# A change to a kernel

A Trainium2 kernel in raw Bass for eight cores. Each change is traced through the code before it is run; then its result is given, and at the end why.

## The inputs

From the reference program:

~~~python
kernel_name = 'mk_decoder_postln_d2_seqx_r8_3af2d2'
~~~

The reference program's inputs, by name, type and shape, before any split over the cores:

~~~text
x: float32 [32, 64, 128]
ctx_1024: float32 [32, 64, 128]
mask_BxS2_ik0: int32 [32, 64]
L0_attn_Wk: float32 [128, 128]
L0_attn_Wq: float32 [128, 128]
L0_attn_Wv: float32 [128, 128]
L0_attn_Wo: float32 [128, 128]
L0_attn_bo: float32 [128]
L0_xattn_Wq: float32 [128, 128]
L0_xattn_Wk: float32 [128, 128]
L0_xattn_Wv: float32 [128, 128]
L0_xattn_Wo: float32 [128, 128]
L0_xattn_bo: float32 [128]
L0_ffn_Wg: float32 [128, 8]
L0_ffn_W1: float32 [8, 128, 256]
L0_ffn_W2: float32 [8, 256, 128]
L1_attn_Wq: float32 [128, 128]
L1_attn_bq: float32 [128]
L1_attn_Wk: float32 [128, 128]
L1_attn_bk: float32 [128]
L1_attn_Wv: float32 [128, 128]
L1_attn_bv: float32 [128]
L1_attn_Wg: float32 [128, 128]
L1_attn_bg: float32 [128]
L1_attn_gamma: float32 [16]
L1_xattn_Wq1: float32 [16, 128, 8]
L1_xattn_bq1: float32 [16, 8]
L1_xattn_Wk1: float32 [16, 128, 8]
L1_xattn_bk1: float32 [16, 8]
L1_xattn_Wv1: float32 [16, 128, 8]
L1_xattn_bv1: float32 [16, 8]
L1_xattn_Wo1: float32 [128, 128]
L1_xattn_bo1: float32 [128]
L1_xattn_Wq2: float32 [16, 128, 8]
L1_xattn_bq2: float32 [16, 8]
L1_xattn_Wk2: float32 [16, 128, 8]
L1_xattn_bk2: float32 [16, 8]
L1_xattn_Wv2: float32 [16, 128, 8]
L1_xattn_bv2: float32 [16, 8]
L1_xattn_Wo2: float32 [128, 128]
L1_xattn_bo2: float32 [128]
L1_ffn_gate_w1: float32 [128, 128]
L1_ffn_gate_b1: float32 [128]
L1_ffn_gate_w2: float32 [8, 128]
L1_ffn_gate_b2: float32 [8]
L1_ffn_W1: float32 [512, 128]
L1_ffn_b1: float32 [512]
L1_ffn_W2: float32 [128, 512]
L1_ffn_b2: float32 [128]
L1_ffn_TW1: float32 [8, 512, 128]
L1_ffn_Tb1: float32 [8, 512]
L1_ffn_TW2: float32 [8, 128, 512]
L1_ffn_Tb2: float32 [8, 128]
~~~

## The kernel

This version passes the check below. Parts that the changes do not touch are left out, as marked.

~~~python
from contextlib import ExitStack
import numpy as np
import concourse.bass as bass
from concourse import mybir
ALU = mybir.AluOpType
ACT = mybir.ActivationFunctionType
AX = mybir.AxisListType
F32 = mybir.dt.float32
BF16 = mybir.dt.bfloat16
I32 = mybir.dt.int32
U32 = mybir.dt.uint32
CORES = 8
B, SEQ, D, H = 32, 64, 128, 16
HD = D // H
GB = 2
GT = GB * SEQ
TT = GT // 128
PAIR = 1
STREAMS = 2
# ... lines 20 to 22 left out
FT = HID1 // 128
# ... lines 24 to 27 left out
MINUS = -1e30
MASKED = ("a0", "c0", "s1")
CAUSAL = ("a0", "s1")
CROSS = ("c0", "c1")
ROUTE_STEPS = 6
# ... lines 33 to 39 stand in the diff
ROWS = {"bo_a": 128, "bo_c0": 128, "bg_r": 128, "bo_c1": 128, "b2": 128, "bv_r": 128, "bv_s": 128,
        "bv_c": 128, "gb2": 8}
def places(widths):
    at, out = 0, {}
    for name, w in widths.items():
        out[name] = (at, at + w)
        at += w
    return out, at
# ... lines 48 to 78 left out
def work(stage):
    s, l, b = stage
    before = {"c0": ("xt", "a0", 0), "m0": ("xt", "c0", 0), "r1": ("xt", "m0", 0), "s1": ("xt", "r1", 0),
              "c1": ("oproj", "s1", 0), "f1": ("xt", "c1", 0)}
    src = [before[l]] if l in before else []
    on = lambda *names: [(n, l, i) for n, i in names]
# ... lines 85 to 157 left out
    if s == "mb":
        return [("PE", 50, [], on(("g1", 0)), "M", None), ("DVE", 300, [0], [], None, "M")]
    if s == "gen1":
        return [("PE", 1830, [], on(("gcol", 0)) + (on(("u", b // 2 - 1)) if b > 1 else []), "ST"[b % 2], None), ("DVE", 600, [0], [], None, "ST"[b % 2])]
    if s == "gen2":
        return [("PE", 1830, [], on(("gcol", 0)) + (on(("out", b // 2 - 1)) if b > 1 else []), "ST"[b % 2], None), ("DVE", 600, [0], [], None, "ST"[b % 2])]
    if s == "u":
        return [("PE", 870, [], on(("gen1", 2 * b), ("gen1", 2 * b + 1)), "Y", None), ("DVE", 600, [0], on(("mb", 0)), None, "Y")]
# ... lines 166 to 170 left out
    return [("PE", 1400, [], on(("act", b), ("gen2", 2 * b), ("gen2", 2 * b + 1)), "M", None), ("DVE", 200, [0], [("xb", "c1", 0)], None, "M")]
HOP = {"PE": 250, "DVE": 130, "ACT": 200, "Pool": 0, "SP": 0}
LAG = 4000
AHEAD = 0.112
# ... lines 175 to 180 stand in the diff
    after = {}
    for stage in STAGES:
        for i, (_, _, own, first, _, _) in enumerate(steps[stage]):
            for j in own:
                after.setdefault((stage, j), []).append((stage, i))
            for f in first:
                for j in range(len(steps[f])):
                    after.setdefault((f, j), []).append((stage, i))
    path = {}
    def rest(op):
        if op not in path:
            path[op] = steps[op[0]][op[1]][1] + max((rest(o) + HOP[steps[op[0]][op[1]][0]] for o in after.get(op, [])), default=0)
        return path[op]
    ended, bank, free = {}, {}, dict.fromkeys(engines, 0.0)
    todo = [(w, stage, i) for w in range(STREAMS) for stage in STAGES for i in range(len(steps[stage]))]
    started = []
    while todo:
        best = None
        for w, stage, i in todo:
            engine, ns, own, first, take, give = steps[stage][i]
            waits = [(stage, j) for j in own] + [(f, j) for f in first for j in range(len(steps[f]))]
# ... lines 202 to 208 stand in the diff
            rank = (at - AHEAD * gain, -gain)
            if best is None or rank < best[0]:
                best = rank, (w, stage, i), at
        _, op, at = best
        w, stage, i = op
        engine, ns, own, first, take, give = steps[stage][i]
        ended[op] = free[engine] = at + ns
        if take:
            bank[w, take] = (at, None)
        if give:
            bank[w, give] = (at, at + ns)
        started.append((at, engine, w, stage))
# ... lines 221 to 224 left out
        for at, engine, w, stage in sorted(started, key=lambda x: x[0]):
# ... lines 226 to 284 left out
        for stage in stages:
# ... lines 286 to 298 left out
def decoder_kernel(nc, x, xT, ctxT, mask, squares, consts, consts1, cols, rows, moe_g, moe_w1, moe_w2,
                   gw2r, ff_w1, ff_w2, ff_tw1, ff_tw2, ff_tb1, ff_tb2, out):
    c_at, c_n = places(CONSTS)
# ... lines 302 to 304 left out
    x_d = x.rearrange("(g w k tt p) d -> g w k p tt d", w=STREAMS, k=PAIR, tt=TT, p=128)
    xT_d = xT.rearrange("d (g w k t) -> g w k d t", w=STREAMS, k=PAIR, t=GT)
    ctxT_d = ctxT.rearrange("d (g w k t) -> g w k d t", w=STREAMS, k=PAIR, t=GT)
    mask_d = mask.rearrange("(g w k b) s -> g w k (b s)", w=STREAMS, k=PAIR, b=GB)
    out_d = out.rearrange("(g w k tt p) d -> g w k p tt d", w=STREAMS, k=PAIR, tt=TT, p=128)
    with ExitStack() as ctx:
        def sb(name, shape, dt=F32):
            return ctx.enter_context(nc.sbuf_tensor(name, shape, dt))
# ... lines 313 to 319 stand in the diff
        wg_sb = sb("wg_sb", [128, E0])
        w1_sb = sb("w1_sb", [128, E0, HID0])
        w2_sb = sb("w2_sb", [128, 2 * E0, D])
        gw2_sb = sb("gw2_sb", [128, 2, 128])
        base1 = sb("base1", [128, HID1])
        base2 = sb("base2", [128, HID1])
        tw1_sb = sb("tw1_sb", [128, 4, 2, HID1])
        tw2_sb = sb("tw2_sb", [128, 4, 2, HID1])
        tb1_sb = sb("tb1_sb", [128, FT, E1])
        tb2_sb = sb("tb2_sb", [128, 2, D])
# ... lines 330 to 336 stand in the diff
            return sq[:, SQUARES.index(name), :]
        def C(name):
            a, b = c_at[name]
            return con[:, a:b]
        def C1(name):
            a, b = c1_at[name]
            return con1[:, a:b]
        def V(name, p0=0, p1=128):
            a, b = v_at[name]
            return col[p0:p1, a:b]
        decay = C1("diff")
        def R(name, p0=0, p1=128, n=128):
            a, _ = r_at[name]
            return row[p0:p1, a:a + n]
        ident = C("ident")
# ... lines 352 to 354 left out
        def stream(tag, number):
# ... lines 356 to 358 left out
            s.sem = {k: semaphore(f"{tag}_{k}") for k in s.tally.total}
            s.bank = {k: ctx.enter_context(nc.psum_tensor(f"{tag}_{k}", [128, 512], F32)) for k in "MSTY"}
            s.own = [group(f"{tag}{k}") for k in range(PAIR)]
            return s
        def group(tag):
# ... lines 364 to 406 left out
            u.r = u.xb
# ... lines 408 to 415 left out
            u.gdiag = u.ctxT[:, :].rearrange("p (n b k) -> p n b k", n=2, b=GB)
            u.mW1 = [PT, u.mW1b[:, :]]
            u.zz = K.rearrange("p (e n) -> p e n", n=HID1)
# ... lines 419 to 429 stand in the diff
        zeroed_b = semaphore("zeroed_b")
        zeroed_t = semaphore("zeroed_t")
        tiny = sb("tiny", [128, 1])
        gexp = semaphore("gexp")
        nsig = semaphore("nsig")
# ... lines 435 to 441 stand in the diff
        class Counts:
            def __init__(self):
                self.seen = {}
            def at(self, s, name, count):
                if count is None or self.seen.get((s.tag, name), 0) >= count:
# ... lines 447 to 449 left out
            def done(self, s, name, stage):
                return self.at(s, name, s.tally.after(name, stage))
            def step(self, s, name, stage, left):
                return self.at(s, name, s.tally.after(name, stage) - left)
            def before(self, s, name, stage):
                return self.at(s, name, s.tally.previous(name, stage))
            def same_kind(self, s, name, stage, lag):
                other = s.tally.same_kind(stage, lag)
                return other and self.at(s, name, s.tally.after(name, other))
        def program(eng, emit):
            emit(0, Counts())
        block = ctx.enter_context(nc.Block())
# ... lines 462 to 489 stand in the diff
            def source(s, l, k):
                u = s.own[k]
                return {"a0": u.xinT, "c1": u.hT}.get(l, u.xT)
            def wait_source(s, l, k, w):
                if l == "a0":
                    if due := w.done(s, f"loaded_xT{k}", ("load", "in", 0, k)):
                        pe.wait_ge(s.sem[f"loaded_xT{k}"], due.count)
                else:
                    before = {"c0": ("xt", "a0", 0, k), "m0": ("xt", "c0", 0, k), "r1": ("xt", "m0", 0, k),
                              "s1": ("xt", "r1", 0, k), "c1": ("oproj", "s1", 0, k), "f1": ("xt", "c1", 0, k)}[l]
                    if due := w.done(s, "free_M", before):
                        pe.wait_ge(s.sem["free_M"], due.count)
            def emit(t, w):
                for who, stage in order["PE"]:
                    s = streams[who]
                    name, l, b, k = stage
                    u = s.own[k]
                    M, S, T, Y = (s.bank[m] for m in "MSTY")
                    X = source(s, l, k)
# ... lines 509 to 515 stand in the diff
                        mq = mm(M[:, 0:GT], W(l + "q"), X[:, :], start=True, stop=True)
                        if l == "r1":
                            if due := w.before(s, "free_T", stage):
                                pe.wait_ge(s.sem["free_T"], due.count)
                            mm(T[:, 0:GT], wrot[:, 0, :], X[:, :], start=True, stop=True)
                            mm(M[:, GT:2 * GT], W(l + "k"), X[:, :], start=True, stop=True).then_inc(s.sem["full_M"], 1)
                            mm(T[:, GT:2 * GT], wrot[:, 1, :], X[:, :], start=True, stop=True).then_inc(s.sem["full_T"], 1)
                        else:
                            mq.then_inc(s.sem["full_M"], 1)
                            if l not in CROSS:
                                if due := w.before(s, "free_T", stage):
                                    pe.wait_ge(s.sem["free_T"], due.count)
                                mm(T[:, 0:GT], W(l + "k"), X[:, :], start=True, stop=True).then_inc(s.sem["full_T"], 1)
                    elif name in ("projv", "kv"):
# ... lines 530 to 540 stand in the diff
                                pe.wait_ge(s.sem["free_T"], due.count)
                            mm(T[:, 0:GT], W(l + "k"), vX[:, :], start=True, stop=True).then_inc(s.sem["full_T"], 1)
                        if due := w.before(s, "free_Y", stage):
                            pe.wait_ge(s.sem["free_Y"], due.count)
                        for q in range(GB):
                            for j2 in range(2):
                                last = mm(Y[64 * j2:64 * j2 + 64, 64 * q:64 * q + 64], vX[:, 64 * q:64 * q + 64],
# ... lines 548 to 554 stand in the diff
                        for t in range(TT):
                            last = mm(M[:, 128 * t:128 * t + 128], X[:, 128 * t:128 * t + 128], W("r1g"), start=True, stop=True)
                        last.then_inc(s.sem["full_M"], 1)
                    elif name == "qk":
                        if l != "r1":
                            if due := w.done(s, "free_M", ("proj", l, 0, k)):
                                pe.wait_ge(s.sem["free_M"], due.count)
                            keys = "kv" if l in CROSS else "proj"
# ... lines 563 to 568 left out
                                pe.wait_ge(s.sem["blocks_q"], due.count)
                        if due := w.before(s, "free_S", stage):
# ... lines 571 to 577 stand in the diff
                            mm(S[:, :], ident_b[:, :], u.mbias[:, b, :].unsqueeze(1).to_broadcast([128, 8, SEQ]), start=True, stop=False)
                        for qh in range(2):
                            last = mm(S[:, 256 * qh:256 * qh + 256].rearrange("p (j k) -> p j k", k=SEQ), u.Q[:, 2 * b + qh, :, :].rearrange("p g q -> p (g q)"),
                                      (u.Kc if l in CROSS else u.K)[:, :, b, :], start=l not in MASKED, stop=l not in MASKED or qh == 1)
                        last.then_inc(s.sem["full_S"], 1)
                    elif name == "tp":
                        if l == "a0":
                            pe.wait_ge(loadedc, 16)
# ... lines 586 to 589 left out
                        for n in range(4):
                            last = nc.tensor.transpose(T[:, 128 * n:128 * n + 128], u.P[:, b % 2, 128 * n:128 * n + 128], ident)
                        last.then_inc(s.sem["full_T"], 1)
                    elif name == "pv":
# ... lines 594 to 600 left out
                        for part in range(1 if l == "r1" else 2):
                            c0 = 64 * part
# ... lines 603 to 611 left out
                    elif name == "oproj":
# ... lines 613 to 617 left out
                        if l == "s1":
                            last = mm(M[:, 0:GT], W("s1o"), u.yT[:, :], start=True, stop=True)
                        for t in range(0 if l == "s1" else TT):
                            part = slice(128 * t, 128 * t + 128)
                            if l == "r1":
                                last = nc.tensor.transpose(M[:, part], u.yT[:, part], ident)
                            else:
                                last = mm(M[:, part], u.yT[:, part], W(l + "o"), start=True, stop=True)
                        last.then_inc(s.sem["full_M"], 1)
                    elif name == "xt":
# ... lines 628 to 630 left out
                            pe.wait_ge(s.sem["free_M"], due.count)
                        for t in range(TT):
# ... lines 633 to 638 stand in the diff
                        for t in range(TT):
                            last = mm(M[:, E0 * t:E0 * t + E0], X[:, 128 * t:128 * t + 128], wg_sb[:, :], start=True, stop=True)
# ... lines 641 to 646 stand in the diff
                        for n in range(2):
                            last = mm(s.bank[bank][:, GT * n:GT * n + GT], w1_sb[:, b, 128 * n:128 * n + 128], X[:, :], start=True, stop=True)
                        last.then_inc(s.sem["full_" + bank], 1)
# ... lines 650 to 655 stand in the diff
                            pe.wait_ge(s.sem["free_" + bank], due.count)
                        for t in range(TT):
                            for n in range(2):
                                last = mm(s.bank[bank][:, 128 * t:128 * t + 128], u.hid[:, b % 2, GT * n + 128 * t:GT * n + 128 * t + 128],
# ... lines 660 to 665 stand in the diff
                        mm(M[:, 0:GT], W("f1g"), X[:, :], start=True, stop=True).then_inc(s.sem["full_M"], 1)
                    elif name == "gcol":
# ... lines 668 to 671 left out
                        for n in range(2):
                            last = mm(M[:, GB * n:GB * n + GB], gw2_sb[:, n, :], u.hm[:, :], start=True, stop=True)
                        last.then_inc(s.sem["full_M"], 1)
                    elif name == "mb":
                        if due := w.before(s, "free_M", stage):
                            pe.wait_ge(s.sem["free_M"], due.count)
                        for b in range(GB):
                            last = mm(M[:, E1 * b:E1 * b + E1], u.hm[:, b:b + 1].to_broadcast([128, 128]), gw2_sb[:, :, :].rearrange("p n (e r) -> p (n e) r", r=32)[:, :, 0],
# ... lines 680 to 691 left out
                    elif name == "u":
# ... lines 693 to 697 left out
                        for n in range(2):
                            q = 2 * b + n
                            for f in range(FT):
                                at = 128 * f + SEQ * n
                                last = mm(Y[:, at:at + SEQ], u.mW1[n][:, 128 * f:128 * f + 128], X[:, SEQ * q:SEQ * q + SEQ], start=True, stop=True)
                        last.then_inc(s.sem["full_Y"], 1)
                    elif name == "out":
# ... lines 705 to 711 left out
                        for n in range(2):
                            q = 2 * b + n
                            o = M[64 * n:64 * n + 64, 0:D]
                            for f in range(FT):
                                mm(o, u.zz[:, b, 128 * f + 64 * n:128 * f + 64 * n + 64], u.mW2[:, n, 128 * f:128 * f + 128], start=(f == 0), stop=False)
# ... lines 717 to 723 stand in the diff
            fn = nc.scalar.activation
            def emit(t, w):
                for who, stage in order["ACT"]:
                    s = streams[who]
                    name, l, b, k = stage
                    u = s.own[k]
                    M, S, T, Y = (s.bank[m] for m in "MSTY")
                    if name == "prep" and who == 0 and b == 0:
                        act.wait_ge(loadedp, LOADEDP)
                        fn(dtmp[:, 0, :], V("gamma"), ACT.Exp, scale=-1.0).then_inc(gexp, 1)
                    elif name == "prep" and who == 0:
                        act.wait_ge(nsig, 3)
                        for j in range(4):
                            dst = decay.rearrange("p (a j k) -> p a j k", a=2, j=4)[:, :, j, :]
                            last = fn(dst, dst, ACT.Exp, scale=dtmp[:, 2, j:j + 1])
# ... lines 739 to 757 left out
                    elif name == "gate":
                        if due := w.done(s, "free_M", stage):
                            act.wait_ge(s.sem["free_M"], due.count)
                        fn(u.gate[:, :, :], u.gz[:, :, :], ACT.Tanh, scale=0.5).then_inc(s.sem["gtanh"], 1)
                    elif name == "qk" and l != "r1":
# ... lines 763 to 765 left out
                        fn(P, P, ACT.Exp, scale=SCALE).then_inc(s.sem["p"], 1)
                    elif name == "tp":
# ... lines 768 to 774 left out
                        fn(o, i, ACT.Copy).then_inc(s.sem["free_T"], 1)
                    elif name == "pv" and l == "r1":
                        if due := w.done(s, "full_Y", ("pv", l, b, k)):
                            act.wait_ge(s.sem["full_Y"], due.count)
                        fn(u.yT[:, SEQ * b:SEQ * b + SEQ], Y[:, 0:SEQ], ACT.Copy).then_inc(s.sem["free_Y"], 1)
                    elif name == "oproj" and l == "s1":
                        if due := w.done(s, "full_M", stage):
                            act.wait_ge(s.sem["full_M"], due.count)
                        fn(u.hT[:, :], M[:, 0:GT], ACT.Identity, bias=V("bo_s")).then_inc(s.sem["free_M"], 1)
                    elif name == "xt":
                        if due := w.done(s, "full_M", stage):
                            act.wait_ge(s.sem["full_M"], due.count)
                        fn(u.xT[:, :], M[:, 0:GT], ACT.Copy).then_inc(s.sem["free_M"], 1)
                    elif name == "logit":
                        if due := w.done(s, "free_M", stage):
                            act.wait_ge(s.sem["free_M"], due.count)
                        fn(u.lg[:, :, :], u.lg[:, :, :], ACT.Exp).then_inc(s.sem["lexp"], 1)
                    elif name == "w1":
# ... lines 793 to 797 left out
                        fn(u.hr[:, b % 2, :], s.bank[bank][:, 0:2 * GT], ACT.Relu).then_inc(s.sem["free_" + bank], 1)
                    elif name == "g1":
                        if due := w.done(s, "full_M", stage):
                            act.wait_ge(s.sem["full_M"], due.count)
                        fn(u.gh[:, :], M[:, 0:GT], ACT.Relu, bias=V("gb1")).then_inc(s.sem["free_M"], 1)
                    elif name == "gelu":
                        if due := w.done(s, "free_Y", ("u", l, b, k)):
                            act.wait_ge(s.sem["free_Y"], due.count)
                        fn(u.zz[:, b, :], u.z[:, b, :], ACT.Square).then_inc(s.sem["zsq"], 1)
                    elif name == "act":
                        if due := w.done(s, "zcub", ("gelu", l, b, k)):
                            act.wait_ge(s.sem["zcub"], due.count)
                        fn(u.zz[:, b, :], u.zz[:, b, :], ACT.Tanh, scale=8 * GELU_A * GELU_C).then_inc(s.sem["tanh"], 1)
                    elif name == "store":
# ... lines 812 to 827 stand in the diff
                for k in range(PAIR):
                    act.wait_ge(s.sem[f"stored{k}"], 16 * STEPS)
        @block.vector
        def _(dve):
# ... lines 832 to 835 left out
            def emit(t, w):
                for who, stage in order["DVE"]:
                    s = streams[who]
                    name, l, b, k = stage
                    u = s.own[k]
                    M, S, T, Y = (s.bank[m] for m in "MSTY")
                    P = u.P[:, b % 2, :]
                    def values():
                        if due := w.done(s, "full_Y", stage):
                            dve.wait_ge(s.sem["full_Y"], due.count)
                        for j2 in range(2):
                            p = slice(64 * j2, 64 * j2 + 64)
                            i = Y[p, 0:GT].rearrange("p (m a d) -> p m a d", a=2, d=HD)
# ... lines 849 to 854 stand in the diff
                                    last = tt(o[:, :, jp, :].rearrange("p (b g) d -> p b g d", b=GB),
                                              i[:, :, jp, :].rearrange("p (b g) d -> p b g d", b=GB),
# ... lines 857 to 860 left out
                    if name == "prep" and who == 0 and b == 0:
                        dve.wait_ge(loadedp, LOADEDP)
# ... lines 863 to 876 left out
                    elif name == "prep" and who == 0:
# ... lines 878 to 880 left out
                    elif name == "mask":
# ... lines 882 to 885 left out
                    elif name in ("proj", "kv"):
                        blocks = (u.K if name == "proj" else u.Kc)[:, :, :, :].rearrange("p j b k -> p j (b k)")
# ... lines 888 to 895 stand in the diff
                            sin = C1("sin").unsqueeze(1).to_broadcast([128, GB, SEQ])
                            if due := w.done(s, "full_T", stage):
# ... lines 898 to 912 left out
                            tt(blocks, each(u.rt1[:, 1, :]), own, ALU.mult).then_inc(s.sem["blocks_k"], 1)
# ... lines 914 to 916 left out
                        if l == "c0":
                            if due := w.done(s, "km", ("mask", "in", 0, k)):
# ... lines 919 to 921 left out
                        if l == "c0":
                            tt(blocks, each(T[:, 0:GT]), u.km[:, :, :], ALU.mult).then_inc(s.sem["free_T"], 1)
                        elif l == "a0":
                            tt(blocks, each(T[:, 0:GT]), own, ALU.mult).then_inc(s.sem["free_T"], 1)
                        else:
                            stt(out=blocks, in0=each(T[:, 0:GT]), scalar=V("bk_" + l[0]), in1=own, op0=ALU.add, op1=ALU.mult)\
                                .then_inc(s.sem["free_T"], 1)
                        if name == "kv":
                            values()
# ... lines 931 to 936 stand in the diff
                           R("bg_r").unsqueeze(1).to_broadcast([128, TT, D]), ALU.add).then_inc(s.sem["free_M"], 1)
                    elif name == "gated":
# ... lines 939 to 942 left out
                    elif name == "qk":
# ... lines 944 to 949 left out
                        if l == "r1":
                            tt(P, S[:, :], decay, ALU.mult).then_inc(s.sem["free_S"], 1)
                            continue
                        v.tensor_reduce(mx, S[:, :].rearrange(rows8, k=SEQ), AX.X, ALU.max).then_inc(s.sem["rowmax"], 1)
# ... lines 954 to 957 left out
                    elif name == "pv" and l != "r1":
                        if due := w.done(s, "full_Y", ("pv", l, b, k)):
                            dve.wait_ge(s.sem["full_Y"], due.count)
                        v.reciprocal(u.rz[:, b % 2, :], Y[:, SEQ:2 * SEQ]).then_inc(s.sem["recip"], 1)
# ... lines 962 to 965 left out
                    elif name == "oproj" and l != "s1":
# ... lines 967 to 979 left out
                        else:
                            if due := w.done(s, "xb", ("xb", {"a0": "in", "c0": "a0", "c1": "r1"}[l], 0, k)):
                                dve.wait_ge(s.sem["xb"], due.count)
                            tt(u.r[:, :, :], new, u.xb[:, :, :], ALU.add).then_inc(s.sem["free_M"], 1)
# ... lines 984 to 1019 left out
                    elif name == "logit":
# ... lines 1021 to 1026 left out
                        tt(u.lg[:, :, :], i, u.lmx[:, :].unsqueeze(2).to_broadcast([128, TT, E0]), ALU.subtract).then_inc(s.sem["free_M"], 1)
# ... lines 1028 to 1068 left out
                    elif name == "g1":
                        if due := w.done(s, "free_M", stage):
                            dve.wait_ge(s.sem["free_M"], due.count)
                        v.tensor_reduce(u.hm[:, :], u.gh[:, :].rearrange("p (b k) -> p b k", k=SEQ), AX.X, ALU.add).then_inc(s.sem["hmean"], 1)
                    elif name == "gcol":
                        if due := w.done(s, "full_M", stage):
                            dve.wait_ge(s.sem["full_M"], due.count)
                        for n in range(2):
                            last = ts(u.gcol[:, n, :], M[:, GB * n:GB * n + GB], 1.0 / SEQ, V("gb2")[:, n:n + 1], ALU.mult, ALU.add)
                        last.then_inc(s.sem["free_M"], 1)
                        if due := w.done(s, "free_M", stage):
                            dve.wait_ge(s.sem["free_M"], due.count)
                        tt(u.gdiag[:, :, :, :].rearrange("p n b k -> p (n b) k"), C1("id32").unsqueeze(1).to_broadcast([128, 2 * GB, 32]),
# ... lines 1082 to 1087 stand in the diff
                            in1=R("gb2", n=E1).unsqueeze(1).to_broadcast([128, GB, E1]), op0=ALU.mult, op1=ALU.add).then_inc(s.sem["free_M"], 1)
                        if due := w.done(s, "free_M", stage):
                            dve.wait_ge(s.sem["free_M"], due.count)
                        for f in range(FT):
                            last = tt(u.gtb[:, f, :, :], u.gall[:, :, :], tb1_sb[:, f, :].unsqueeze(1).to_broadcast([128, GB, E1]), ALU.mult)
# ... lines 1093 to 1098 left out
                        stt(out=u.mb[:, :, :], in0=u.gall2[:, :].rearrange("p (f b) -> p f b", b=GB), scalar=0.5,
                            in1=b1h[:, :].unsqueeze(2).to_broadcast([128, FT, GB]), op0=ALU.mult, op1=ALU.add).then_inc(s.sem["mb"], 1)
                    elif name == "gen1":
# ... lines 1102 to 1112 stand in the diff
                            dve.wait_ge(s.sem["full_Y"], due.count)
                        if due := w.done(s, "mb", ("mb", l, 0, k)):
                            dve.wait_ge(s.sem["mb"], due.count)
                        stt(out=u.z[:, b, :].rearrange("p (a k) -> p a k", k=SEQ), in0=Y[:, :].rearrange("p (a k) -> p a k", k=SEQ), scalar=0.5,
                            in1=u.mb[:, :, :].rearrange("p f b -> p (f b)").unsqueeze(2).to_broadcast([128, 2 * FT, SEQ]),
# ... lines 1118 to 1129 left out
                    elif name == "out":
                        if due := w.done(s, "full_M", stage):
                            dve.wait_ge(s.sem["full_M"], due.count)
                        if due := w.done(s, "xb", ("xb", "c1", 0, k)):
                            dve.wait_ge(s.sem["xb"], due.count)
                        tt(u.r[:, b, :], M[:, 0:D], u.xb[:, b, :], ALU.add).then_inc(s.sem["free_M"], 1)
# ... lines 1136 to 1139 left out
            dve.wait_ge(loadedc, 16)
# ... lines 1141 to 1143 left out
        def _(pool):
            tt = nc.gpsimd.tensor_tensor
            def emit(t, w):
                for who, stage in order["Pool"]:
                    s = streams[who]
                    name, l, b, k = stage
                    u = s.own[k]
                    if name == "xb":
                        if l == "in":
                            if due := w.done(s, f"loaded_x{k}", ("load", "in", 0, k)):
                                pool.wait_ge(s.sem[f"loaded_x{k}"], due.count)
                        else:
# ... lines 1156 to 1161 stand in the diff
                        if due := w.done(s, "keep", stage):
                            pool.wait_ge(s.sem["keep"], due.count)
                        heads = [128, 4, GT]
                        tt(u.km[:, :, :], u.keep.unsqueeze(1).to_broadcast(heads), C("jmask").unsqueeze(2).to_broadcast(heads), ALU.mult)\
# ... lines 1166 to 1170 left out
                    elif name == "ln1":
                        if due := w.done(s, "vareps", stage):
                            pool.wait_ge(s.sem["vareps"], due.count)
                        tt(u.rstd[:, :], u.ve[:, :], C("neghalf"), ALU.pow).then_inc(s.sem["rstd"], 1)
# ... lines 1175 to 1181 left out
            for s in streams:
                for u in s.own:
# ... lines 1184 to 1190 stand in the diff
    f = lambda a: np.ascontiguousarray(np.asarray(a))
    def parity(w):
        return w.reshape(w.shape[:-1] + (H // 2, 2, HD)).swapaxes(-3, -2).reshape(w.shape)
    heads = lambda w: np.asarray(w).transpose(1, 0, 2).reshape(D, D)
    T = lambda name: np.asarray(i[name]).T
    sq = {"a0q": T("L0_attn_Wq"), "a0k": T("L0_attn_Wk"), "a0v": parity(T("L0_attn_Wv")), "a0o": T("L0_attn_Wo"),
# ... lines 1197 to 1204 left out
    k = np.arange(SEQ)[None, None, None, :]
    full = np.zeros((128, 2, 4, SEQ), np.float32)
    ones = np.zeros((128, 2, 2, 2, HD), np.float32)
# ... lines 1208 to 1210 left out
    con = {"ident": np.eye(128), "causal": (full + np.where(k <= q, 0.0, MINUS)).reshape(128, 512),
# ... lines 1212 to 1215 left out
    con1 = {"cos": np.cos(ang), "sin": np.sin(ang), "diff": (full + np.maximum(q - k, 0)).reshape(128, 512),
# ... lines 1217 to 1220 left out
    col = {"bq_r": c("L1_attn_bq"), "bk_r": c("L1_attn_bk"), "bqp_r": c("L1_attn_bq")[p ^ 1], "bkp_r": c("L1_attn_bk")[p ^ 1],
# ... lines 1222 to 1225 left out
    row = {"bo_a": r("L0_attn_bo"), "bo_c0": r("L0_xattn_bo"), "bg_r": r("L1_attn_bg"), "bo_c1": r("L1_xattn_bo2"),
# ... lines 1227 to 1256 left out
~~~

## The check

Each version is built for the chip and then run in the instruction-level simulator with its race detector on. The run must end, and the outputs must be finite and agree with the reference within bounds. A version can fail by a data race, a semaphore race, a deadlock, NaN or inf, wrong values, a read of memory that it has not written, or a refusal by the build. The simulator fills memory that was never written with NaN and refuses most reads of bytes that still belong to an earlier tile. The race detector takes semaphore waits and drains, with what follows from them, as order. Queue order serves between TensorE's matmuls and transposes, except in the row-tile case below; on another engine it does not order a compute instruction's write after an earlier compute instruction's read, whatever the distance. It also counts as data races, when nothing orders them, two engines on one PSUM bank and 32-partition quadrant, reads included; two matmuls from different row tiles of one tiling mode into one bank and quadrant; and two Pool instructions in which different Q7 cores both read or both write the same 16 partitions, the cores being counted from each operand's start partition. A wait on an engine's compute instruction covers its earlier compute instructions. Most reads of SBUF or PSUM bytes last written under another tensor's name are refused, padding included.

## Change 1, to the kernel above

~~~diff
--- before.py
+++ after.py
@@ -33,7 +33,7 @@
 SQUARES = ["a0q", "a0k", "a0v", "a0o", "c0q", "c0k", "c0v", "c0o", "r1q", "r1k", "r1v", "r1g",
            "s1q", "s1k", "s1v", "s1o", "c1q", "c1k", "c1v", "c1o", "f1g"]
 N_SQ0 = 8
-CONSTS = {"ident": 128, "causal": 512, "jmask": 4, "ones": 64, "iota": 8, "neghalf": TT}
+CONSTS = {"ident": 128, "jmask": 4, "ones": 64, "iota": 8, "neghalf": TT, "causal": 512}
 CONSTS1 = {"cos": 64, "sin": 64, "diff": 512, "id32": 32, "sign": 1}
 COLS = {"bq_r": 1, "bk_r": 1, "bqp_r": 1, "bkp_r": 1, "bq_s": 1, "bk_s": 1, "bo_s": 1, "bq_c": 1,
         "bk_c": 1, "gb1": 1, "b1": 4, "gb2": 2, "gamma": 4}
@@ -175,6 +175,7 @@
 JITTER = {(0, ('xt', 'c0', 0)): -5000, (0, ('w2', 'm0', 2)): 88000, (0, ('qk', 'r1', 1)): 2000, (0, ('tp', 's1', 1)):
           -5000, (0, ('ln1', 'c1', 0)): 42000, (0, ('gen2', 'f1', 0)): -17000, (0, ('gen2', 'f1', 1)): -4000, (1,
           ('ln2', 'r1', 0)): -2000, (1, ('kv', 'c1', 0)): -2000, (1, ('oproj', 's1', 0)): -7000}
+EARLIEST = {("prep", "r1", 0): 24000, ("kv", "c0", 0): 9000, ("mask", "in", 0): 6000, ("xb", "in", 0): 8000}
 def merged():
     engines = ("SP", "PE", "DVE", "ACT", "Pool")
     steps = {stage: work(stage) for stage in STAGES}
@@ -202,7 +203,7 @@
             waits += [(stage, j) for j in range(i) if steps[stage][j][0] == engine]
             if any((w,) + x not in ended for x in waits) or take and bank.get((w, take), (0, 0))[1] is None:
                 continue
-            at = max([free[engine]] + [ended[(w,) + x] + HOP[steps[x[0]][x[1]][0]] * (steps[x[0]][x[1]][0] != engine or engine != "PE")
+            at = max([free[engine], EARLIEST.get(stage, 0)] + [ended[(w,) + x] + HOP[steps[x[0]][x[1]][0]] * (steps[x[0]][x[1]][0] != engine or engine != "PE")
                                        + (50 if engine == "PE" else 0) for x in waits]
                      + ([bank.get((w, take), (0, 0))[1] + 200] if take else []))
             gain = rest((stage, i)) - LAG * w + JITTER.get((w, stage), 0)
@@ -313,7 +314,9 @@
         def semaphore(name):
             return ctx.enter_context(nc.semaphore(name))
         sq = sb("sq", [128, len(SQUARES), 128])
-        con = sb("con", [128, c_n])
+        c_small = c_at["causal"][0]
+        con = sb("con", [128, c_small])
+        causal_f = sb("causal_f", [128, 2, SEQ])
         con1 = sb("con1", [128, c1_n])
         col = sb("col", [128, v_n])
         row = sb("row", [128, r_n])
@@ -330,7 +333,7 @@
         wrot = sb("wrot", [128, 2, 128])
         brot = sb("brot", [128, 2])
         ident_b = sb("ident_b", [128, 128], BF16)
-        causal_b = sb("causal_b", [128, 512], BF16)
+        causal_b = sb("causal_b", [128, 2, SEQ], BF16)
         b1h = sb("b1h", [128, FT])
         dtmp = sb("dtmp", [128, 4, 4])
         def W(name):
@@ -419,11 +422,18 @@
             u.z = u.P
             return u
         streams = (stream("f", 0), stream("s", 1))
-        loaded0 = semaphore("loaded0")
-        loaded1 = semaphore("loaded1")
+        loaded_qk0 = semaphore("loaded_qk0")
+        loaded_vo0 = semaphore("loaded_vo0")
+        loaded_causal = semaphore("loaded_causal")
+        loaded_c0 = semaphore("loaded_c0")
+        loaded_gate = semaphore("loaded_gate")
+        loaded_w1 = semaphore("loaded_w1")
+        loaded_w2 = semaphore("loaded_w2")
         loadedp = semaphore("loadedp")
         loaded2 = semaphore("loaded2")
+        loaded_f1 = semaphore("loaded_f1")
         loadedc = semaphore("loadedc")
+        loaded_bo = semaphore("loaded_bo")
         loadedr = semaphore("loadedr")
         zeroed_q = semaphore("zeroed_q")
         zeroed_v = semaphore("zeroed_v")
@@ -435,7 +445,7 @@
         decayed = semaphore("decayed")
         made = semaphore("made")
         masks_made = semaphore("masks_made")
-        LOADED0, LOADEDP, LOADED1, LOADED2 = 16, 3 * 16, 4 * 16, (6 + 5) * 16
+        LOADEDP, LOADED_F1 = 3 * 16, (6 + 4) * 16
         class Due:
             def __init__(self, count):
                 self.count = count
@@ -462,28 +472,27 @@
         @block.sync
         def _(sp):
             each = [(s, u, (0, s.number, k)) for k in range(PAIR) for s in streams for u in (s.own[k],)]
-            sp.dma_start(sq[:, 0:4, :], squares[:, 0:4, :]).then_inc(loaded0, 16)
+            sp.dma_start(sq[:, 0:2, :], squares[:, 0:2, :]).then_inc(loaded_qk0, 16)
             for s, u, at in each:
                 sp.dma_start(u.xinT[:, :], xT_d[at]).then_inc(s.sem["loaded_xT0"], 16)
+            sp.dma_start(sq[:, 2:4, :], squares[:, 2:4, :]).then_inc(loaded_vo0, 16)
             for s, u, at in each:
-                sp.dma_start(u.x[:, :, :], x_d[at]).then_inc(s.sem["loaded_x0"], 16)
-            for s, u, at in each:
+                sp.dma_start(u.ctxT[:, :], ctxT_d[at]).then_inc(s.sem["loaded_ctx0"], 16)
                 sp.dma_start(u.mask_i, mask_d[at].partition_broadcast(128)).then_inc(s.sem["loaded_mask0"], 16)
-                sp.dma_start(u.ctxT[:, :], ctxT_d[at]).then_inc(s.sem["loaded_ctx0"], 16)
-            sp.dma_start(sq[:, 4:8, :], squares[:, 4:8, :]).then_inc(loaded1, 16)
-            sp.dma_start(wg_sb[:, :], moe_g).then_inc(loaded1, 16)
-            sp.dma_start(w1_sb[:, :, :], moe_w1).then_inc(loaded1, 16)
-            sp.dma_start(w2_sb[:, :, :], moe_w2).then_inc(loaded1, 16)
+            sp.dma_start(sq[:, 4:8, :], squares[:, 4:8, :]).then_inc(loaded_c0, 16)
+            sp.dma_start(wg_sb[:, :], moe_g).then_inc(loaded_gate, 16)
+            sp.dma_start(w1_sb[:, :, :], moe_w1).then_inc(loaded_w1, 16)
+            sp.dma_start(w2_sb[:, :, :], moe_w2).then_inc(loaded_w2, 16)
             sp.dma_start(sq[:, N_SQ0 + 2:, :], squares[:, N_SQ0 + 2:, :]).then_inc(loaded2, 16)
-            sp.dma_start(gw2_sb[:, :, :], gw2r).then_inc(loaded2, 16)
-            sp.dma_start(base1[:, :], ff_w1).then_inc(loaded2, 16)
-            sp.dma_start(base2[:, :], ff_w2).then_inc(loaded2, 16)
-            sp.dma_start(tw1_sb[:, :, :, :], ff_tw1).then_inc(loaded2, 16)
-            sp.dma_start(tw2_sb[:, :, :, :], ff_tw2).then_inc(loaded2, 16)
-            sp.dma_start(tb1_sb[:, :, :], ff_tb1).then_inc(loaded2, 16)
+            sp.dma_start(gw2_sb[:, :, :], gw2r).then_inc(loaded_f1, 16)
+            sp.dma_start(base1[:, :], ff_w1).then_inc(loaded_f1, 16)
+            sp.dma_start(base2[:, :], ff_w2).then_inc(loaded_f1, 16)
+            sp.dma_start(tw1_sb[:, :, :, :], ff_tw1).then_inc(loaded_f1, 16)
+            sp.dma_start(tw2_sb[:, :, :, :], ff_tw2).then_inc(loaded_f1, 16)
+            sp.dma_start(tb1_sb[:, :, :], ff_tb1).then_inc(loaded_f1, 16)
             sp.wait_ge(zeroed_b, 1)
             for e in range(4):
-                sp.dma_start(tb2_sb[32 * e:32 * e + 1, :, :], ff_tb2[e:e + 1]).then_inc(loaded2, 16)
+                sp.dma_start(tb2_sb[32 * e:32 * e + 1, :, :], ff_tb2[e:e + 1]).then_inc(loaded_f1, 16)
         @block.tensor
         def _(pe):
             mm = nc.tensor.matmul
@@ -509,7 +518,6 @@
                     if name == "proj":
                         if l == "r1":
                             pe.wait_ge(made, 1)
-                            pe.wait_ge(loaded2, LOADED2)
                         wait_source(s, l, k, w)
                         if due := w.before(s, "free_M", stage):
                             pe.wait_ge(s.sem["free_M"], due.count)
@@ -530,11 +538,13 @@
                         vX = X
                         if name == "projv":
                             if l == "r1":
-                                pe.wait_ge(loaded2, LOADED2)
+                                pe.wait_ge(loaded2, 16)
+                            elif l == "a0":
+                                pe.wait_ge(loaded_vo0, 16)
                             wait_source(s, l, k, w)
                         else:
                             vX = u.ctxT
-                            pe.wait_ge(*((loaded1, LOADED1) if l == "c0" else (loaded2, LOADED2)))
+                            pe.wait_ge(loaded_c0 if l == "c0" else loaded2, 16)
                             if due := w.done(s, f"loaded_ctx{k}", ("load", "in", 0, k)):
                                 pe.wait_ge(s.sem[f"loaded_ctx{k}"], due.count)
                             if due := w.before(s, "free_T", stage):
@@ -548,7 +558,7 @@
                                           W(l + "v")[:, 64 * j2:64 * j2 + 64], start=True, stop=True)
                         last.then_inc(s.sem["full_Y"], 1)
                     elif name == "gate":
-                        pe.wait_ge(loaded2, LOADED2)
+                        pe.wait_ge(loaded2, 16)
                         wait_source(s, l, k, w)
                         if due := w.before(s, "free_M", stage):
                             pe.wait_ge(s.sem["free_M"], due.count)
@@ -571,7 +581,8 @@
                             pe.wait_ge(s.sem["free_S"], due.count)
                         if l in CAUSAL:
                             pe.wait_ge(masks_made, 2)
-                            mm(S[:, :], ident_b[:, :], causal_b[:, :], start=True, stop=False)
+                            mm(S[:, :].rearrange("p (a j k) -> p a j k", a=2, j=4), ident_b[:, :],
+                               causal_b[:, :, :].unsqueeze(2).to_broadcast([128, 2, 4, SEQ]), start=True, stop=False)
                         elif l == "c0":
                             if due := w.done(s, "keep", ("mask", "in", 0, k)):
                                 pe.wait_ge(s.sem["keep"], due.count)
@@ -633,6 +644,7 @@
                             last = nc.tensor.transpose(M[:, 128 * t:128 * t + 128], u.x[:, t, :], ident)
                         last.then_inc(s.sem["full_M"], 1)
                     elif name == "logit":
+                        pe.wait_ge(loaded_gate, 16)
                         wait_source(s, l, k, w)
                         if due := w.before(s, "free_M", stage):
                             pe.wait_ge(s.sem["free_M"], due.count)
@@ -641,6 +653,7 @@
                         last.then_inc(s.sem["full_M"], 1)
                     elif name == "w1":
                         bank = "ST"[b % 2]
+                        pe.wait_ge(loaded_w1, 16)
                         wait_source(s, l, k, w)
                         if due := w.before(s, "free_" + bank, stage):
                             pe.wait_ge(s.sem["free_" + bank], due.count)
@@ -650,6 +663,7 @@
                     elif name == "w2":
                         bank = "YM"[b % 2]
                         hid = "hid_" + "ST"[b % 2]
+                        pe.wait_ge(loaded_w2, 16)
                         if due := w.done(s, hid, ("w1", l, b, k)):
                             pe.wait_ge(s.sem[hid], due.count)
                         if due := w.before(s, "free_" + bank, stage):
@@ -660,6 +674,7 @@
                                           w2_sb[:, 2 * b + n, :], start=(n == 0), stop=(n == 1))
                         last.then_inc(s.sem["full_" + bank], 1)
                     elif name == "g1":
+                        pe.wait_ge(loaded_f1, LOADED_F1)
                         wait_source(s, l, k, w)
                         if due := w.before(s, "free_M", stage):
                             pe.wait_ge(s.sem["free_M"], due.count)
@@ -717,7 +732,7 @@
                             for m in range(2):
                                 last = mm(o, u.gcol[:, m, q:q + 1].to_broadcast([128, 64]), tb2_sb[:, m, :], start=False, stop=(m == 1))
                         last.then_inc(s.sem["full_M"], 1)
-            pe.wait_ge(loaded0, LOADED0)
+            pe.wait_ge(loaded_qk0, 16)
             program(pe, emit)
         @block.scalar
         def _(act):
@@ -812,16 +827,21 @@
                         if due := w.done(s, "x", ("ln2", l, 0, k)):
                             act.wait_ge(s.sem["x"], due.count)
                         act.dma_start(out_d[t, s.number, k], u.x[:, :, :]).then_inc(s.sem[f"stored{k}"], 16)
-            act.dma_start(con[:, :], consts).then_inc(loadedc, 16)
-            act.dma_start(row[:, :], rows.partition_broadcast(128)).then_inc(loadedr, 16)
-            act.dma_start(con1[:, :], consts1).then_inc(loadedp, 16)
-            act.dma_start(col[:, :], cols).then_inc(loadedp, 16)
-            act.dma_start(sq[:, N_SQ0:N_SQ0 + 2, :], squares[:, N_SQ0:N_SQ0 + 2, :]).then_inc(loadedp, 16)
+            act.dma_start(con[:, :], consts[:, 0:c_small]).then_inc(loadedc, 16)
+            act.dma_start(causal_f[:, :, :], consts[:, c_small:].rearrange("p (a j k) -> p a j k", a=2, j=4)[:, :, 0, :]).then_inc(loaded_causal, 16)
             act.wait_ge(zeroed_t, 1)
             fn(tiny[:, :], tiny[:, :], ACT.Exp)
+            for s in streams:
+                act.dma_start(s.own[0].x[:, :, :], x_d[0, s.number, 0]).then_inc(s.sem["loaded_x0"], 16)
             act.wait_ge(loadedc, 16)
             fn(ident_b[:, :], ident, ACT.Copy).then_inc(masks_made, 1)
-            fn(causal_b[:, :], C("causal"), ACT.Copy).then_inc(masks_made, 1)
+            act.wait_ge(loaded_causal, 16)
+            fn(causal_b[:, :, :], causal_f[:, :, :], ACT.Copy).then_inc(masks_made, 1)
+            act.dma_start(row[:, 0:256], rows[0:256].partition_broadcast(128)).then_inc(loaded_bo, 16)
+            act.dma_start(col[:, :], cols).then_inc(loadedp, 16)
+            act.dma_start(con1[:, :], consts1).then_inc(loadedp, 16)
+            act.dma_start(sq[:, N_SQ0:N_SQ0 + 2, :], squares[:, N_SQ0:N_SQ0 + 2, :]).then_inc(loadedp, 16)
+            act.dma_start(row[:, 256:], rows[256:].partition_broadcast(128)).then_inc(loadedr, 16)
             act.wait_ge(zeroed_q, STREAMS * PAIR)
             program(act, emit)
             for s in streams:
@@ -849,6 +869,7 @@
                             to = u.Vc if name == "kv" else u.V
                             o = to[p, :, :, :, :, :].rearrange("p m a b c d -> p m (a b) c d")[:, :, 0:4:3, j2, :]
                             if l in ("r1", "s1", "c1"):
+                                dve.wait_ge(loadedr, 16)
                                 bv = r_at["bv_" + l[0]][0] + 64 * j2
                                 rowv = row[p, bv:bv + 64].unsqueeze(1).to_broadcast([64, GB, 64])
                                 for jp in range(2):
@@ -888,8 +909,6 @@
                         own = C("jmask").unsqueeze(2).to_broadcast([128, 4, GT])
                         each = lambda a: a.unsqueeze(1).to_broadcast([128, 4, GT])
                         if l == "r1":
-                            dve.wait_ge(loadedr, 16)
-                            dve.wait_ge(loaded2, LOADED2)
                             if due := w.done(s, "full_M", stage):
                                 dve.wait_ge(s.sem["full_M"], due.count)
                             cos = C1("cos").unsqueeze(1).to_broadcast([128, GB, SEQ])
@@ -931,6 +950,7 @@
                     elif name == "projv":
                         values()
                     elif name == "gate":
+                        dve.wait_ge(loadedr, 16)
                         if due := w.done(s, "full_M", stage):
                             dve.wait_ge(s.sem["full_M"], due.count)
                         tt(u.gz[:, :, :], M[:, 0:GT].rearrange("p (t d) -> p t d", t=TT),
@@ -1082,6 +1102,8 @@
                            u.gcol[:, :, :].rearrange("p n b -> p (n b)").unsqueeze(2).to_broadcast([128, 2 * GB, 32]), ALU.mult)\
                             .then_inc(s.sem["gdiag"], 1)
                     elif name == "mb":
+                        dve.wait_ge(loaded_f1, LOADED_F1)
+                        dve.wait_ge(loadedr, 16)
                         if due := w.done(s, "full_M", stage):
                             dve.wait_ge(s.sem["full_M"], due.count)
                         stt(out=u.gall[:, :, :], in0=M[:, 0:GB * E1].rearrange("p (b e) -> p b e", e=E1), scalar=1.0 / SEQ,
@@ -1102,11 +1124,13 @@
                         bank = "ST"[b % 2]
                         if due := w.done(s, "full_" + bank, stage):
                             dve.wait_ge(s.sem["full_" + bank], due.count)
+                        dve.wait_ge(loaded_f1, LOADED_F1)
                         tt(u.mW1[b % 2], s.bank[bank][:, :], base1[:, :], ALU.add).then_inc(s.sem["free_" + bank], 1)
                     elif name == "gen2":
                         bank = "ST"[b % 2]
                         if due := w.done(s, "full_" + bank, stage):
                             dve.wait_ge(s.sem["full_" + bank], due.count)
+                        dve.wait_ge(loaded_f1, LOADED_F1)
                         tt(u.mW2[:, b % 2, :], s.bank[bank][:, :], base2[:, :], ALU.add).then_inc(s.sem["free_" + bank], 1)
                     elif name == "u":
                         if due := w.done(s, "full_Y", stage):
@@ -1156,6 +1180,8 @@
                             if due := w.done(s, "x", ("ln2", l, 0, k)):
                                 pool.wait_ge(s.sem["x"], due.count)
                         bias = {"in": "bo_a", "a0": "bo_c0", "r1": "bo_c1", "c1": "b2"}[l]
+                        if l in ("r1", "c1"):
+                            pool.wait_ge(loadedr, 16)
                         tt(u.xb[:, :, :], u.x[:, :, :], R(bias).unsqueeze(1).to_broadcast([128, TT, D]), ALU.add)\
                             .then_inc(s.sem["xb"], 1)
                     elif name == "mask":
@@ -1184,7 +1210,7 @@
                     nc.gpsimd.memset(u.Q[:], 0.0).then_inc(zeroed_q, 1)
             nc.gpsimd.memset(tb2_sb[:], 0.0).then_inc(zeroed_b, 1)
             pool.wait_ge(loadedc, 16)
-            pool.wait_ge(loadedr, 16)
+            pool.wait_ge(loaded_bo, 16)
             program(pool, emit)
 def _lay_out(i, core):
     own = slice(core * (B // CORES), (core + 1) * (B // CORES))
~~~

### Trace

1. The diff, hunk by hunk.
 - `CONSTS`: "causal" moves last.
 - `EARLIEST` sets a floor on the modelled start of four stages.
 - `con` shrinks; `causal_f` is new; `causal_b` becomes [128, 2, 64].
 - `loaded0/1/2` are split into `loaded_qk0`, `loaded_vo0`, `loaded_c0`, `loaded_gate`, `loaded_w1`, `loaded_w2`, `loaded2`, `loaded_f1`. `loaded_causal` and `loaded_bo` are new.
 - SP: loads reordered, and the `x` loads leave this queue.
 - PE: waits changed in proj, projv/kv, gate, logit, w1, w2 and g1, plus the causal matmul into bank S.
 - ACT: preamble DMAs reordered, `x` loads added, `row` split at 256.
 - DVE: waits moved from proj r1 to values, gate, mb, gen1 and gen2.
 - Pool: the initial `loadedr` wait becomes `loaded_bo`; xb for r1 and c1 waits `loadedr`.

2. Constant layout. TT = 128/128 = 1, so the widths before causal are 128+4+64+8+1 = 205. `c_small` = 205 and c_n = 717. `con` receives `consts[:, 0:c_small]`, and every `C(...)` name still printed (ident, jmask, neghalf) lies under 205. No printed `C("causal")` remains. Does the host pack by `CONSTS` order? The packing lines are left out. The dict literal starts ident, causal, so a pack in dict order would break, but nothing printed shows one.

3. The causal mask. The source is `consts[:, c_small:]`, 512 wide, split a=2, j=4, k=64 and taken at j=0, giving [128, 2, 64] to match `causal_f`. Is the mask the same for all four j? It is `full + np.where(k <= q, 0.0, MINUS)`. Rows of S come from `u.Q[...]` as (g q) and columns are (qh, j, k), so the query position within a half sits on the partition and the half qh in the columns, while j is a head index. q's definition is left out, but causality cannot depend on the head slot. The moving operand broadcasts to [128, 2, 4, 64], 512 elements with three free dims and step 0 on j. The output is all of S viewed the same way, one 2 KiB bank. Both operands are bf16. `start=True` clears the bank's `has_written` bits and later matmuls use `start=False` for MASKED layers, as accumulation requires. This closes.

4. Who fills `causal_b` before PE reads it? ACT waits `loaded_causal` 16, copies, and increments `masks_made` to 2; PE waits `masks_made` 2. `ident_b` follows `loadedc` 16. Each of these semaphores has one DMA, so 16 is the full count the Trainium skill on DMA asks for. The `mbias` matmul of c0 comes after a0's wait on PE.

5. First squares. `sq[:, 0:2]` is a0q, a0k, and PE waits `loaded_qk0` 16 before its program. `sq[:, 2:4]` is a0v, a0o: projv a0 waits `loaded_vo0`. The a0o read in oproj follows on PE, since pv needs the values from projv. Closed.

6. c0. `sq[:, 4:8]` is c0q, c0k, c0v, c0o. kv c0 waits `loaded_c0`. Proj c0 reads `W("c0q")` and waits only for its source. Could it precede kv c0 on PE, now that kv c0 is held to 9000? Only the first kv c0 on PE matters. Proj c0 needs xt a0, behind load, proj, qk, the row maximum, subtraction, exp, transpose, pv, oproj, both norm stages and xt, for two streams sharing engines. Their costs are mostly left out; at the printed scale of 200 to 600 ns a step plus hops this chain comes out beyond 9 us. xb in, floored at 8000, also precedes a0's oproj, which waits `xb`. So kv c0 should be first; this rests on estimated costs.

7. MoE weights. logit waits `loaded_gate`, w1 `loaded_w1`, w2 `loaded_w2`, each one DMA and 16. The old total on `loaded1` was 4 × 16, and all four parts now have a waiter.

8. r1. Proj r1 reads r1q, r1k (indices 8, 9, loaded under `loadedp`) and `wrot`. It waits `made`, which follows DVE's prep with its `loadedp` wait of 48, met by exactly col, con1 and sq[8:10]. Dropping `loaded2` is sound because squares 10 and up are not read there. projv, gate and kv c1 wait `loaded2` 16, now a single DMA. DVE's proj r1 reads cos and sin from `con1`; `full_M` implies `made`, hence prep, hence `loadedp`.

9. Does flooring prep at 24000 expose a reader of `col` or `con1` that relied on an early prep? s1, c1 and f1 readers other than kv c1 come after r1 proj. kv c1 on DVE reads `V("bk_c")` with no `loadedp` wait of its own. It reuses `Kc` and `Vc`, so it follows c0's qk and pv. Its remaining path is short, so `AHEAD * gain` favours m0 work, which keeps taking banks T and Y from about that time. That pushes kv c1 past 24000, while prep, with a longer path, ranks at least level. The kv cost row is left out, so this is likely rather than proved.

10. Could the floor deadlock prep? PE proj r1 waits `made`, and DVE must have prep ahead of proj r1. m0 lies between: w1 and w2 over every expert in two streams, well beyond 24 us. Orders come from one timeline sorted by start, so cross-engine orders agree.

11. `row`. bo_a is 0:128, bo_c0 128:256, bg_r from 256. `row[:, 0:256]` counts on `loaded_bo`, which Pool awaits; the rest counts on `loadedr`. Readers past 256: values for r1, s1, c1 (wait added), gate (added), mb's gb2 (added), Pool xb r1 and c1 (added). "in" and "a0" use only the first part. Closed.

12. f1 loads. gw2, base1, base2, tw1, tw2 and tb1 are six DMAs, tb2 four: 10 × 16 = 160 = `LOADED_F1`. Every wait asks the full total, so completion order is irrelevant. PE waits at g1, before gcol, gen and out. DVE waits in mb, gen1 and gen2 ahead of tb1, base1 and base2. `tb2_sb` rows follow `zeroed_b`. `W("f1g")` is under `loaded2`, awaited on PE at r1.

13. `x` loads. ACT issues both, `x_d[0, s.number, 0]` into `own[0].x`, 16 each on that stream's own `loaded_x0`; xb in waits it. With B/8 = 4 batches, two streams of GB = 2 make one step, so index 0 covers everything. ACT waits `zeroed_t` first, and nothing printed makes that wait for `x`. Mask and ctxT keep their semaphores.

14. Space: `con` drops 2048 bytes per partition, `causal_b` 768, and `causal_f` adds 512, so usage falls.

15. Weighing. No certain fault is found. The riskiest accesses are c0q in proj c0, covered only by the earlier kv c0 wait on `loaded_c0`, and `bk_c` in kv c1, covered by prep's `dve.wait_ge(loadedp, LOADEDP)`. Both rest on the modelled order, and both look satisfied. If either slipped, it would be a data race. The forecast is a pass.

Verdict before the run: it passes the check (chance of passing: 80 in 100).

### Result

The version passed the check. It also gave the right result on a Trainium2 chip.

## Why change 1 passed

A near version failed with a data race:

~~~text
RaceCondition: Single-core race (core 0)
READ(w2_sb) without proper synchronization with prior op WRITE(w2_sb) that updates loaded_w2 to 16, but this READ only waited on loaded_w2 >= 0. The prior op is SDMA packets on HWDGE queue of SP (qSPDynamicHW) engines 0,1,2,3,4,5,6,7,8,9,10,11,12,13,14,15 (#11 on engine 0).
Prior Instruction I-63 :  SP DMACopy out=[dt.float32@w2_sb_set:[[2048, 128], [1, 2048]]] in=[dt.float32@in_moe_w2_set:[[2048, 128], [1, 2048]]] queue=qSPDynamicHW mode=Copy oob_is_err=True cce_op=AluOpType.bypass single_packet=False ant_dge_precooked=True  update:S[loaded_w2]+=16
[cut]
~~~

From that version to this one:

~~~diff
--- before.py
+++ after.py
@@ -654,6 +654,5 @@
                     elif name == "w1":
                         bank = "ST"[b % 2]
-                        if b == 0:
-                            pe.wait_ge(loaded_w1, 16)
+                        pe.wait_ge(loaded_w1, 16)
                         wait_source(s, l, k, w)
                         if due := w.before(s, "free_" + bank, stage):
@@ -665,6 +664,5 @@
                         bank = "YM"[b % 2]
                         hid = "hid_" + "ST"[b % 2]
-                        if b == 0:
-                            pe.wait_ge(loaded_w2, 16)
+                        pe.wait_ge(loaded_w2, 16)
                         if due := w.done(s, hid, ("w1", l, b, k)):
                             pe.wait_ge(s.sem[hid], due.count)
~~~

The deciding rule follows from the check and the message: the first reader on an engine in issue order is ordered behind the load if it has itself waited on the DMA's semaphore, follows an instruction on that engine that did, or waits on work of another engine that did, as PE's proj r1 does through `made`; here nothing else orders it. Here the place most exposed is the MoE weights. `w2_sb` and `w1_sb` each now have their own semaphore, with one DMA of 16, and `for who, stage in order["PE"]` issues stages in the order of a cost model, not by expert number.

In the near version only the stage with `b == 0` waited. The message says the READ of `w2_sb` "only waited on loaded_w2 >= 0", so a `w2` stage with another `b` came first on PE. Likely that was expert 1. The message does not name the reader, and the `work` row for `w2` is left out.

The passing version has `pe.wait_ge(loaded_w2, 16)` in every `w2` stage, so whichever expert comes first waits. `pe.wait_ge(loaded_w1, 16)` does the same in `w1`; a race on `w1_sb` is not named by that message. Each count of 16 has a single DMA behind it, so by the Trainium skill on DMA it means all the data landed.

The trace in hindsight. Step 7 decided the real risk: it found a waiter for each of the four loads, but did not ask whether the wait covers any expert that comes first, which is what the near version missed. Step 15 put the risk at `c0q` and `bk_c` instead. Steps 6 and 9 guessed at orders from costs mostly left out, step 10 guessed that m0 runs well beyond 24 us, step 3 rested on the unseen packing of `consts`, and step 8 on the unseen body of prep. The pass settles these for the built order: no race on `c0q` or `bk_c`, no deadlock, and a mask that agrees with the reference. Recounted: 205, 717, 160 and the byte changes of 2048, 768 and 512 hold.

To carry over. When one load semaphore is split into several and stages are ordered by a cost model, check that each reader of a buffer waits itself, that the stage holding the wait really comes first on that engine, or that the reader waits on another engine's work that followed the load's wait; a wait guarded by `b == 0` does not show that.
